# Image block with state-space scan, convolutions, attention and routed experts

A Trainium2 kernel in Tile, and a series of changes to it. Each change is traced through the code, then its result is given.

The state-space part runs as `parts` (b, n, h) of `NSTEP` = 16 steps, four values of `q` times four of `g`; in each step ScalarE makes `dA`, VectorE forms `dBu` from `dts` and `bs` and scans it into `hs`; once for each `q` TensorE sums four `hs` into `yp`. `scan` also issues work of the part before it (`before`), of the part behind it (`behind`) and of the next `n` (`group`), and `beat()` lets generators such as `convolutions` run between steps. All matmul outputs and the `dBu` tiles share tag `ps`: eight slots, one PSUM bank each. The parts are issued inside `tc.manual_schedule(engines=ALL)`, read here as keeping code order on each engine, semaphores between engines are generated from the accesses to each tile, and a slot passes on when every access of its tile is done.

## The inputs

The reference program's inputs, by name, type and shape:

~~~text
x: float32 [4, 256, 32, 32]
L0_conv_norm_w: float32 [256]
L0_conv_norm_b: float32 [256]
L0_conv_skip_scale: float32 [1]
L0_conv_m_inw: float32 [4, 256, 64]
L0_conv_m_convw: float32 [4, 128, 4]
L0_conv_m_convb: float32 [4, 128]
L0_conv_m_xpw: float32 [4, 36, 128]
L0_conv_m_dtw: float32 [4, 128, 4]
L0_conv_m_dtb: float32 [4, 128]
L0_conv_m_alog: float32 [4, 128, 16]
L0_conv_m_d: float32 [4, 128]
L0_conv_m_outw: float32 [4, 64, 128]
L0_conv_qdw_w: float32 [4, 64, 3]
L0_conv_qdw_b: float32 [4]
L0_conv_qpw_w: float32 [4, 4, 1]
L0_conv_qpw_b: float32 [4]
L0_conv_rdw_w: float32 [256, 1, 3]
L0_conv_rdw_b: float32 [256]
L0_conv_rpw_w: float32 [256, 256, 1]
L0_conv_rpw_b: float32 [256]
L0_conv_fdw_w: float32 [512, 1, 3]
L0_conv_fdw_b: float32 [512]
L0_conv_fpw_w: float32 [256, 512, 1]
L0_conv_fpw_b: float32 [256]
L0_conv_lc_w: float32 [256, 1, 3]
L0_conv_lc_b: float32 [256]
L0_conv_attn_inw: float32 [768, 256]
L0_conv_attn_inb: float32 [768]
L0_conv_attn_outw: float32 [256, 256]
L0_conv_attn_outb: float32 [256]
L0_conv_lgn_w: float32 [256]
L0_conv_lgn_b: float32 [256]
L0_conv_fc_w: float32 [256, 512]
L0_conv_fc_b: float32 [256]
L0_conv_dwc_w: float32 [256, 1, 3, 3]
L0_conv_dwc_b: float32 [256]
L0_conv_proj_w: float32 [256, 256]
L0_conv_proj_b: float32 [256]
L0_ffn_Wg: float32 [256, 8]
L0_ffn_bg: float32 [8]
L0_ffn_W1: float32 [8, 256, 1024]
L0_ffn_b1: float32 [8, 1024]
L0_ffn_W2: float32 [8, 1024, 256]
L0_ffn_b2: float32 [8, 256]
~~~

## The kernel

This version passes the check below. Parts that the changes do not touch are left out, as marked.

~~~python
from contextlib import ExitStack
import concourse.bass as bass
import concourse.tile as tile
from concourse import mybir
from concourse.bass import ds, ts
from concourse.masks import make_identity
from concourse._compat import with_exitstack
F32 = mybir.dt.float32
AF = mybir.ActivationFunctionType
ALU = mybir.AluOpType
AX = mybir.AxisListType
P = 128
C = 256
NC2 = C // P
HH = WW = 32
N = HH * WW
HALF = 512
NB, DM, DIN, DS, DTR, KC = 4, 64, 128, 16, 4, 4
NHEAD, HD = 8, 32
NE, DFF = 8, 1024
NHC = DFF // P
LEFT = KC - 1
_VECS = [
# ... lines 24 to 29 left out
_AT = {}
# ... lines 31 to 34 left out
NCOL = _ncol
SPAN, INVERSE, ADDED = 1e18, 1e12, 1e-19
LATE, LATEST = 4, 3
LOG_EXP = "natural_log_exp_and_others"
@with_exitstack
def kernel_body(ctx: ExitStack, tc: tile.TileContext, *args):
    nc = tc.nc
    B = args[0].shape[0]
    fpool = ctx.enter_context(tc.tile_pool(name="flag", bufs=1))
    sums = fpool.tile([P, 2, B * 4], F32, name="sums")
    bad = fpool.tile([1, 1], mybir.dt.int32, name="bad")
# ... lines 46 to 79 left out
):
    nc = tc.nc
    shifted = sums is None
    B = x.shape[0]
    cpool = ctx.enter_context(tc.tile_pool(name="consts", bufs=1))
    psum = ctx.enter_context(tc.tile_pool(name="psum", bufs=8, space=bass.MemoryType.PSUM))
    def ps_tile(name):
        return psum.tile([P, HALF], F32, tag="ps", name=name)
    dram = ctx.enter_context(tc.tile_pool(name="x1_dram", bufs=1, space=bass.MemoryType.DRAM))
    XL = [dram.tile([P, NC2, N], F32, name=f"XL_{b}") for b in range(B)]
    V = cpool.tile([P, NCOL], F32, name="V")
    nc.scalar.dma_start(V, vecs)
    def col(name, i=0, rows=slice(0, P)):
        at = _AT[name] + i
        return V[rows, at : at + 1]
    ident = cpool.tile([P, P], F32, name="ident")
    make_identity(nc, ident)
    ones_mean = cpool.tile([P, P], F32, name="ones_mean")
    nc.gpsimd.memset(ones_mean, 1.0 / C)
    eps6 = cpool.tile([P, 1], F32, name="eps6")
    nc.gpsimd.memset(eps6, 1e-6)
    eps5 = cpool.tile([P, 1], F32, name="eps5")
    nc.gpsimd.memset(eps5, 1e-5)
    eps11 = cpool.tile([P, 1], F32, name="eps11")
    nc.gpsimd.memset(eps11, 1e-11)
    added = cpool.tile([P, 1], F32, name="added")
    nc.gpsimd.memset(added, ADDED)
    one = cpool.tile([P, 1], F32, name="one")
# ... lines 108 to 112 left out
    with tc.tile_pool(name="w_conv", bufs=1) as wp, tc.tile_pool(
        name="act8", bufs=8
    ) as act8, tc.tile_pool(name="act4", bufs=7) as act4, tc.tile_pool(
        name="act2", bufs=17
    ) as act2, tc.tile_pool(name="steps", bufs=2) as actd, tc.tile_pool(
        name="steps4", bufs=6
    ) as acts, tc.tile_pool(name="rows", bufs=3) as actc, tc.tile_pool(
        name="small", bufs=1
    ) as small, tc.tile_pool(
        name="spread", bufs=2, space=bass.MemoryType.DRAM
    ) as spread:
        XN = {}
        def place_xn(b):
            xn = XN[b] = act8.tile([P, NC2, N + LEFT], F32, tag="a8", name=f"xn_{b}")
            nc.gpsimd.memset(xn[:, :, 0:LEFT], 0.0)
            for c in range(NC2):
                nc.sync.dma_start(xn[:, c, LEFT:], x[b, ts(c, P), :])
        place_xn(0)
        later = []
        def load(ap, name, eng=None):
            t = wp.tile(list(ap.shape), F32, name=name)
            if eng is None:
                later.append((t, ap))
            else:
                eng.dma_start(t, ap)
            return t
# ... lines 139 to 144 left out
        qdwT_s = wp.tile([P, NC2 * 3 * NB + 32 - NB], F32, name="qdwT_s")
        qpwT_s = wp.tile([P, C], F32, name="qpwT_s")
        qdw_b = wp.tile([P, 1], F32, name="qdw_b")
# ... lines 148 to 150 left out
        wqkT_s = wp.tile([P, NC2, 4, P], F32, name="wqkT_s")
        qk_b = wp.tile([P, 4], F32, name="qk_b")
        vb = wp.tile([P, NC2], F32, name="vb")
        ob = wp.tile([P, NC2], F32, name="ob")
        prb = wp.tile([P, NC2], F32, name="prb")
        fcm = wp.tile([P, 2 * NC2, 1], F32, name="fcm")
        fcb = wp.tile([P, NC2], F32, name="fcb")
# ... lines 158 to 232 left out
        GD, GS = DIN // 32, DS // 4
        states = [ts(i, 32) for i in range(4)]
        quads = wp.tile([P, 32], F32, name="quads")
        nc.vector.tensor_reduce(quads, ident.rearrange("p (s g) -> p g s", s=4), AX.X, ALU.add)
        A = wp.tile([P, GD, NB, GS], F32, name="A")
        inwk = wp.tile([P, NC2, KC, DIN], F32, name="inwk")
        wdt = wp.tile([P, NB, DIN], F32, name="wdt")
        al = act4.tile([P, GD, NB * DS], F32, tag="a4", name="al")
# ... lines 241 to 243 left out
        dtw_s = act4.tile([DTR, NB, DIN], F32, tag="a4", name="dtw_s")
        nc.scalar.dma_start(dtw_s, dtwT)
        def weights():
            for n in range(NB):
# ... lines 248 to 254 left out
                )
                taps = ps(f"taps_{n}")
                nc.tensor.matmul(
                    taps, ones, diag.rearrange("p k d -> p (k d)"), start=True, stop=True
# ... lines 259 to 266 left out
            for n in range(NB):
                xp = ps(f"xpw_{n}")
                nc.tensor.transpose(xp[0:DTR, 0:P], xpwT_s[:, n, 0:DTR], ident)
                xpw = a2(f"xpw_s_{n}", DTR)
                nc.scalar.copy(xpw[:, 0:P], xp[0:DTR, 0:P])
                yield 1
                wd = ps(f"wd_{n}")
                nc.tensor.matmul(wd[:, 0:P], xpw[:, 0:P], dtw_s[:, n, :], start=True, stop=True)
                nc.scalar.copy(wdt[:, n, :], wd[:, 0:P])
# ... lines 276 to 285 left out
        def ps(name):
            return psum.tile([P, HALF], F32, tag="ps", name=name)
        def a8(name):
            return act8.tile([P, NC2, N], F32, tag="a8", name=name)
        def a8_padded(name):
            t = act8.tile([P, NC2, N + 2], F32, tag="a8", name=name)
            nc.gpsimd.memset(t[:, :, 0:1], 0.0)
            nc.gpsimd.memset(t[:, :, N + 1 : N + 2], 0.0)
            return t
        def a4(name):
            return act4.tile([P, N], F32, tag="a4", name=name)
        def a2(name, rows=P):
            return act2.tile([rows, HALF], F32, tag="a2", name=name)
        def half(h):
            return ts(h, HALF)
        loaded = [None]
        def log_exp():
            if loaded[0] != LOG_EXP:
                nc.scalar.preload_act_table_set(LOG_EXP)
                loaded[0] = LOG_EXP
        def root(r, var, eps, scale=1.0):
            log_exp()
            nc.scalar.activation(r, var, AF.Ln, bias=eps, scale=scale)
            nc.scalar.activation(r, r, AF.Exp, scale=-0.5)
        def product(name, w, co, chunks):
            out = ps(name)
            for ci, chunk in enumerate(chunks):
                nc.tensor.matmul(
                    out, w[:, ci, ts(co, P)], chunk, start=(ci == 0), stop=(ci == len(chunks) - 1)
                )
            return out
        def column_mean(name, chunks):
            out = ps(name)
            for ci, chunk in enumerate(chunks):
                nc.tensor.matmul(
                    out, ones_mean, chunk, start=(ci == 0), stop=(ci == len(chunks) - 1)
                )
            return out
        def in_turn(items, make, use, lag=2, every=1):
            made, lag = [], lag // every
            for at in range(len(items) + lag):
                if at >= lag:
                    use(items[at - lag], made[at - lag])
                if at < len(items):
                    made.append(make(items[at]))
                yield every
        CO_H = [(co, h) for co in range(NC2) for h in range(2)]
# ... lines 333 to 343 left out
        def edge(d):
            return slice(max(0, -d), HH - max(0, d)), slice(max(0, d), HH - max(0, -d))
        XM = {}
        def first_normalised():
            xn = XN[0]
            def part(c, h):
                return xn[:, c, ds(LEFT + h * HALF, HALF)]
# ... lines 351 to 377 left out
            def part(c, h):
                return xn[:, c, ds(LEFT + h * HALF, HALF)]
            yield 4
            def centre(h, mean):
                for c in range(NC2):
                    nc.vector.tensor_tensor(part(c, h), part(c, h), mean, ALU.subtract)
# ... lines 384 to 411 left out
        T = {}
        LEAD = 3
        NSTEP = GS * GD
        def where(n):
            return n // 2, slice((n % 2) * DM, (n % 2) * DM + DM)
        def project_u(b, n, h):
            c, rows = where(n)
            up = T[b, n, h, "up"] = ps(f"up_{b}_{n}_{h}")
            for k in range(KC):
                nc.tensor.matmul(
                    up, inwk[rows, c, k, :], XN[b][rows, c, ds(k + h * HALF, HALF)],
                    start=(k == 0), stop=(k == KC - 1),
                )
        def project_z(b, n, h):
            c, rows = where(n)
            zp = T[b, n, h, "zp"] = ps(f"zp_{b}_{n}_{h}")
            nc.tensor.matmul(
                zp, inwT_s[rows, c, ts(1, DIN)], XN[b][rows, c, ds(LEFT + h * HALF, HALF)],
                start=True, stop=True,
            )
        def copy_z(b, n, h):
            if h == 0:
                T[b, n, "z"] = a4(f"z_{b}_{n}")
            nc.scalar.copy(T[b, n, "z"][:, half(h)], T[b, n, h, "zp"])
        def silu(b, n):
            u = T[b, n, "u"] = a4(f"u_{b}_{n}")
            for h in range(2):
                nc.scalar.activation(
                    u[:, half(h)], T[b, n, h, "up"], AF.Silu, bias=col("convb", n)
                )
            for at in T.pop("z", []) + [(b, n, "z")]:
                nc.scalar.activation(T[at], T[at], AF.Silu)
            loaded[0] = None
            log_exp()
        def project_dt(b, n, h):
            dtp = T[b, n, h, "dtp"] = ps(f"dtp_{b}_{n}_{h}")
            nc.tensor.matmul(
                dtp, wdt[:, n, :], T[b, n, "u"][:, half(h)], start=True, stop=True
            )
# ... lines 451 to 458 left out
        def sum_dt(b, n, h, eng=nc.gpsimd):
            both = T[b, n, h, "dt"] = actd.tile([P, 2, HALF], F32, tag="dt", name=f"dt_{b}_{n}_{h}")
            eng.tensor_tensor(both[:, 0, :], T[b, n, h, "low"], T[b, n, h, "over"], ALU.add)
        def times_u(b, n, h, eng=nc.gpsimd):
            both = T[b, n, h, "dt"]
            eng.tensor_tensor(
                both[:, 1, :], both[:, 0, :], T[b, n, "u"][:, half(h)], ALU.mult
            )
        def spread_dt(b, n, h, g):
            t = T[b, n, h, "dts", g] = acts.tile(
                [P, 2, HALF], F32, tag="dts", name=f"dts_{b}_{n}_{h}_{g}"
            )
            for r in states:
                nc.sync.dma_start(t[r], T[b, n, h, "dt"][ts(g, 32)])
        def project_c(b, n, h):
            cp = T[b, n, h, "cp"] = ps(f"cp_{b}_{n}_{h}")
            nc.tensor.matmul(
                cp[0:DS], xpwT_s[:, n, DTR + DS :], T[b, n, "u"][:, half(h)], start=True, stop=True
            )
        def copy_c(b, n, h):
            c_rows = a2(f"c_{b}_{n}_{h}", DS)
            nc.scalar.copy(c_rows, T[b, n, h, "cp"][0:DS])
            cd = T[b, n, h, "cd"] = spread.tile([DS, HALF], F32, tag="cd", name=f"cd_{b}_{n}_{h}")
            nc.sync.dma_start(cd, c_rows)
        def spread_c(b, n, h, q):
            t = T[b, n, h, "cs", q] = actc.tile([P, HALF], F32, tag="cs", name=f"cs_{b}_{n}_{h}_{q}")
            for i, r in enumerate(states):
                s = 4 * q + i
                nc.sync.dma_start(t[r], T[b, n, h, "cd"][s : s + 1, :].to_broadcast([32, HALF]))
        def spread_b(b, n, h, q):
            bs = T[b, n, h, "bs", q] = ps(f"bs_{b}_{n}_{h}_{q}")
            for i, r in enumerate(states):
                s = DTR + 4 * q + i
                nc.tensor.matmul(
                    bs[r], xpwT_s[:, n, s : s + 1].to_broadcast([P, 32]),
                    T[b, n, "u"][:, half(h)], start=True, stop=True,
                )
        def decay(b, n, h, i):
            q, g = divmod(i, GD)
            dA = T[b, n, h, "dA", i] = a2(f"dA_{b}_{n}_{h}_{i}")
            nc.scalar.activation(
                dA, T[b, n, h, "dts", g][:, 0, :], AF.Exp, scale=A[:, g, n, q : q + 1]
            )
        def step(b, n, h, i):
            q, g = divmod(i, GD)
            dBu = ps(f"dBu_{b}_{n}_{h}_{i}")
            nc.vector.tensor_tensor(
                dBu, T[b, n, h, "dts", g][:, 1, :], T[b, n, h, "bs", q], ALU.mult
            )
            hs = T[b, n, h, "hs", i] = a2(f"hs_{b}_{n}_{h}_{i}")
            if h == 0 and i == 0:
                T[b, n, "last"] = small.tile([P, NSTEP], F32, tag="last", name=f"last_{b}_{n}", bufs=2)
            last = T[b, n, "last"][:, i : i + 1]
            nc.vector.tensor_tensor_scan(
                hs, T[b, n, h, "dA", i], dBu, 0.0 if h == 0 else last, ALU.mult, ALU.add
            )
            if h == 0:
                nc.gpsimd.tensor_copy(last, hs[:, HALF - 1 : HALF])
            nc.gpsimd.tensor_tensor(hs, hs, T[b, n, h, "cs", q], ALU.mult)
        def sums_of(b, n, h, q):
            if q == 0:
                T[b, n, h, "yp"] = ps(f"yp_{b}_{n}_{h}")
            for g in range(GD):
                nc.tensor.matmul(
                    T[b, n, h, "yp"][ts(g, 32)], quads, T[b, n, h, "hs", q * GD + g],
                    start=(q == 0), stop=(q == GS - 1),
                )
        def gather(b, n, h):
            y = T[b, n, h, "y"] = a2(f"y_{b}_{n}_{h}")
            nc.vector.scalar_tensor_tensor(
                y, T[b, n, "u"][:, half(h)], col("dskip", n), T[b, n, h, "yp"], ALU.mult, ALU.add
            )
            nc.gpsimd.tensor_tensor(y, y, T[b, n, "z"][:, half(h)], ALU.mult)
        def project_out(b, n, h):
            _, rows = where(n)
            op = T[b, n, h, "op"] = ps(f"op_{b}_{n}_{h}")
            nc.tensor.matmul(op[rows], moutT_s[:, n, :], T[b, n, h, "y"], start=True, stop=True)
        def add_skip(b, n, h):
            c, rows = where(n)
            if n == 0 and h == 0:
                XM[b] = a8_padded(f"xm_{b}")
            nc.vector.scalar_tensor_tensor(
                XM[b][rows, c, ds(1 + h * HALF, HALF)], XN[b][rows, c, ds(LEFT + h * HALF, HALF)],
                col("skip", 0, rows), T[b, n, h, "op"][rows], ALU.mult, ALU.add,
            )
        before = {
            1: [(sums_of, GS - 1)], 3: [(gather,)], 6: [(project_out,)], 8: [(add_skip,)],
        }
        behind = {
            0: [(project_dt,)], 2: [(softplus,)], 4: [(sum_dt,)], 5: [(times_u,)],
            10: [(spread_dt, 0)], 11: [(spread_dt, 1)], 13: [(spread_b, 0), (spread_dt, 2), (spread_c, 0)],
            14: [(spread_dt, 3)],
        }
        group = [
            {
                3: [(project_z, 0)], 5: [(copy_z, 0)], 6: [(project_z, 1)], 8: [(copy_z, 1)],
                9: [(project_u, 0)], 10: [(project_u, 1)], 12: [(silu,)],
            },
            {3: [(project_c, 0)], 5: [(copy_c, 0)], 7: [(project_c, 1)], 9: [(copy_c, 1)]},
        ]
        parts = [(b, n, h) for b in range(B) for n in range(NB) for h in range(2)]
        def first_part():
            u = T[0, 0, "u"] = a4("u_0_0")
            for h in range(2):
# ... lines 563 to 568 left out
                if h == 0:
# ... lines 570 to 572 left out
                    times_u(0, 0, 0, nc.vector)
                    for g in range(GD):
                        spread_dt(0, 0, 0, g)
            for h in range(2):
                project_c(0, 0, h)
                copy_c(0, 0, h)
            spread_c(0, 0, 0, 0)
            spread_b(0, 0, 0, 0)
            for h in range(2):
                project_z(0, 0, h)
                copy_z(0, 0, h)
            T["z"] = [(0, 0, "z")]
            for i in range(LEAD):
                decay(0, 0, 0, i)
        def scan(at, i, stop):
            b, n, h = parts[at]
            q, g = divmod(i, GD)
            if at > 0:
                for what, *args in before.get(i, ()):
                    if parts[at - 1] not in finished:
                        what(*parts[at - 1], *args)
            if at + 1 < len(parts):
                for what, *args in behind.get(i, ()):
                    if what is not spread_b or not stop:
                        what(*parts[at + 1], *args)
            nb, nn = (b, n + 1) if n + 1 < NB else (b + 1, 0)
            if nb < B:
                for what, *args in group[h].get(i, ()):
                    what(nb, nn, *args)
            if g == 1 and q + 1 < GS:
                spread_b(b, n, h, q + 1)
            if g == 0 and q + 1 < GS:
                spread_c(b, n, h, q + 1)
            if g == 1 and q > 0:
                sums_of(b, n, h, q - 1)
            ahead = i + LEAD
            if ahead < NSTEP:
                decay(b, n, h, ahead)
            elif at + 1 < len(parts) and not stop:
                decay(*parts[at + 1], ahead - NSTEP)
            step(b, n, h, i)
        finished = set()
        def finish_part(at):
            part = parts[at]
            finished.add(part)
            sums_of(*part, GS - 1)
            yield 1
            gather(*part)
            yield 2
            project_out(*part)
            yield 1
            add_skip(*part)
            yield 1
        def resume(at):
            spread_b(*parts[at], 0)
            for i in range(LEAD):
                decay(*parts[at], i)
        XM2 = {}
        def convolutions(b):
            xl = XM2[b] = a8_padded(f"xl_{b}")
            nc.sync.dma_start(xl[:, :, 1 : N + 1], XL[b])
            yield 4
            d = [a8(f"d4_{b}_{i}") for i in range(2)]
            for c in range(NC2):
                yield from depthwise3(d[0], c, xl, c, "fdw_w", c, col("fdw_b", c))
            while not T.get(("whole", b)):
                yield 1
            xm = XM.pop(b)
            qd, qs = ps(f"qd_{b}"), a2(f"qs_{b}")
            for k in range(3):
                for i in range(4):
                    h, c = divmod(i, 2)
                    nc.tensor.matmul(
                        qd[ts(i, 32)], qdwT_s[:, ds((3 * c + k) * NB, 32)],
                        xm[:, c, ds(k + h * HALF, HALF)],
                        start=(k == 0), stop=(k == 2),
                    )
                yield 1 if k else 0
            yield 1
            nc.scalar.activation(qs, qd, AF.Identity, bias=qdw_b)
            yield 1
            def gate(c):
                gp = []
                for h in range(2):
                    gp.append(ps(f"gp_{b}_{c}_{h}"))
                    r = ts(h, 64)
                    nc.tensor.matmul(
                        gp[h], qpwT_s[r, ts(c, P)], qs[r], start=True, stop=True
                    )
                return gp
# ... lines 663 to 679 left out
            def residual(at, r):
                co, h = at
                inner = xm[:, co, ds(1 + h * HALF, HALF)]
                nc.vector.scalar_tensor_tensor(inner, r, col("rpw_b", co), inner, ALU.add, ALU.add)
# ... lines 684 to 699 left out
            def mixed(at, r):
                co, h = at
                inner = xl[:, co, ds(1 + h * HALF, HALF)]
                nc.vector.scalar_tensor_tensor(inner, r, col("fpw_b", co), inner, ALU.add, ALU.add)
            yield from in_turn(
                CO_H, lambda at: product(
                    f"fp_{b}_{at[0]}_{at[1]}", fpwT_s, at[0],
                    [d[ci // 2][:, ci % 2, half(at[1])] for ci in range(4)],
                ), mixed, lag=2 if b == B - 1 else 4, every=1 if b == B - 1 else 2,
            )
            yield from prepared(b)
        def largest(b, g, q, k):
            each = small.tile([P, 4, N // P, 2], F32, tag="each", name=f"each_{b}_{g}")
            for i in range(4):
                r = ts(i, HD)
                for qt in range(N // P):
                    for h in range(2):
                        sp = ps(f"sp_{b}_{g}_{i}_{qt}_{h}")
                        nc.tensor.matmul(
                            sp, q[r, ts(qt, P)], k[r, half(h)], start=True, stop=True
# ... lines 720 to 723 left out
            mneg = small.tile([P, 4 * N // P, 1], F32, tag="mneg", name=f"mneg_{b}_{g}")
            nc.vector.tensor_reduce(
                mneg, each.rearrange("p i t h -> p (i t) h"), AX.X, ALU.min
            )
            tp = ps(f"mT_{b}_{g}")
            nc.tensor.transpose(tp[0 : 4 * N // P, 0:P], mneg.rearrange("p i a -> p (i a)"), ident)
            mT = small.tile([4 * N // P, P], F32, tag="mT", name=f"mT_{b}_{g}")
# ... lines 731 to 738 left out
        OT, XLOC, QKV = {}, {}, {}
        NK = N // P
        def prepared(b):
            xm2 = XM2[b]
            v8 = a8(f"v8_{b}").rearrange("p c (t x) -> p (c t) x", x=C)
            def values(t2):
                vp = ps(f"vp_{b}_{t2}")
                for t in range(2):
                    for ci in range(NC2):
# ... lines 748 to 772 left out
        def attention(b):
            v8, qk = QKV.pop(b)
            rows = [
                largest(b, g, qk[g][:, 0, :], qk[g][:, 1, :]) if shifted else None
                for g in range(2)
            ]
            yield 1
            steps = [(g, h, kt) for g in range(2) for h in range(2) for kt in range(NK)]
            def logits(g, h, kt):
                q, k = qk[g][:, 0, :], qk[g][:, 1, :]
                sts = [ps(f"st_{b}_{g}_{h}_{kt}_{i}") for i in range(4)]
                for i in range(4):
                    r = ts(i, HD)
                    nc.tensor.matmul(
                        sts[i], k[r, ts(kt, P)], q[r, half(h)], start=True, stop=not shifted
                    )
                    if shifted:
# ... lines 790 to 800 left out
            def sum_pair():
                kt, acc, es = pairs.pop()
                for i in range(4):
                    nc.tensor.matmul(
                        acc[ts(i, HD)], ones[:, 0:HD], es[i], start=(kt == 1), stop=(kt == NK - 1)
                    )
            def end_block(g, h, values, total):
                low, out = a2(f"low_{b}_{g}_{h}"), OT[b][g][:, half(h)]
                at = (2 * b + g) * 2 + h
                keep = [None, None] if shifted else [sums[:, i, at : at + 1] for i in range(2)]
                nc.scalar.activation(low, total, AF.Copy, accum_out=keep[0])
                nc.scalar.activation(low, low, AF.Ln, bias=added)
                nc.scalar.activation(low, low, AF.Exp, scale=-1.0, accum_out=keep[1])
                nc.vector.tensor_tensor(out, values, low, ALU.mult)
            for at, (g, h, kt) in enumerate(steps):
                es = ahead
                if at + 1 < len(steps):
                    ahead = logits(*steps[at + 1])
                if kt == 0:
                    accs = [ps(f"av_{b}_{g}_{h}_{w}") for w in range(2)]
                for i in range(4):
                    nc.tensor.matmul(
# ... lines 823 to 827 left out
                if kt % 2 == 0:
                    first = es
                else:
                    for i in range(4):
                        nc.vector.tensor_tensor(first[i], first[i], es[i], ALU.add)
                    pairs.append((kt, accs[1], first))
                    if ending:
                        end_block(*ending.pop())
                if kt == NK - 1:
                    ending.append((g, h, *accs))
                if at == len(steps) - 3:
                    T["attended", b] = True
                yield 1
            sum_pair()
            yield 1
            end_block(*ending.pop())
            yield 1
        def local(b):
            yield 3
            XLOC[b] = a8(f"xloc_{b}")
            for c in range(NC2):
                yield from depthwise3(XLOC[b], c, XM2[b], c, "lc_w", c, col("lc_b", c))
            del XM2[b]
        XC = {}
        def pace(b, ticks):
            if b == B - 1:
                T["pace",] = ticks
        def inverse_deviation(name, xc, alone):
            r = a4(f"r_{name}")
            def squares(h):
                sq = [a2(f"sq_{name}_{h}_{c}") for c in range(NC2)]
                for c in range(NC2):
                    nc.scalar.activation(sq[c], xc[:, c, half(h)], AF.Square)
                return sq
            if alone:
# ... lines 863 to 870 left out
                yield 1
            else:
                for h in range(2):
                    sq = squares(h)
# ... lines 875 to 883 left out
        def joined(b):
            xloc, oT = XLOC.pop(b), OT.pop(b)
            pace(b, PACE["product"])
            xglo = a8(f"xglo_{b}")
# ... lines 888 to 899 left out
            yield from in_turn(
# ... lines 901 to 904 left out
                lambda at, r: nc.scalar.activation(
                    xc[:, at[0], half(at[1])], r, AF.Identity, bias=fcb[:, at[0] : at[0] + 1]
                ), lag=3 if b < B - 2 else 2,
            )
            T["joining", b] = True
# ... lines 910 to 918 left out
        def around(b):
            xc = XC.pop(b)
            mv = small.tile([P, NC2, 2], F32, tag="mv", name=f"mv_{b}")
            for c in range(NC2):
                st = small.tile([P, 2, 6], F32, tag="bn", name=f"bn_{b}_{c}", bufs=2)
# ... lines 924 to 927 left out
            rs = small.tile([P, NC2, 2], F32, tag="rs", name=f"rs_{b}")
# ... lines 929 to 937 left out
            for c in range(NC2):
                xz.append(
                    act4.tile([P, HH, WW], F32, tag="a4", name=f"xz_{b}_{c}")
# ... lines 941 to 950 left out
                for k in (0, 1, 2, 3, 5, 6, 7, 8):
                    acc = xi[:, c, :].rearrange("p (i j) -> p i j", j=WW)
                    (to_i, at_i), (to_j, at_j) = (edge(d - 1) for d in divmod(k, 3))
                    nc.vector.scalar_tensor_tensor(
                        acc[:, to_i, to_j], xz[c][:, at_i, at_j], col("dwc_w", 9 * c + k),
                        acc[:, to_i, to_j], ALU.mult, ALU.add,
                    )
                    yield 1 if k % 2 else 0
        def sent_off(b):
            xc = XC.pop(b)
            if b == B - 2:
                yield 6
            def centre(h, mean):
                for c in range(NC2):
                    nc.vector.tensor_tensor(
                        xc[:, c, half(h)], xc[:, c, half(h)], mean, ALU.subtract
                    )
# ... lines 968 to 976 left out
            def residual(at, r):
                co, h = at
                inner = xr[:, co, half(h)]
                nc.vector.scalar_tensor_tensor(
                    inner, r, prb[:, co : co + 1], inner, ALU.add, ALU.add
                )
# ... lines 983 to 989 left out
            for ticks in experts.dispatch(
                b, xr, act8.tile(experts.XR, F32, tag="a8", name=f"XR_{b}"), root,
# ... lines 992 to 998 left out
        def tiles():
            order = [(s, i) for s, n in enumerate(experts.SERIES) for i in range(n)]
            order = order[: len(order) - LATE]
            got, xs, tables = {}, {}, experts.tables
            def temp(name, shape):
                return act2.tile(shape, F32, tag="a2", name=name)
            experts.count_up(0, temp)
            yield 5
            def known(n):
                return experts.counted >= B - 3 + order[n][0]
            def sent(n):
                return T.get(("sent", B - 3 + order[n][0]))
            tables_of = set()
            def table(n):
                tables_of.add(n)
                if order[n][1] == 0:
                    tables.append(experts.series(order[n][0], temp))
            def load(n):
# ... lines 1017 to 1020 left out
                else:
                    w = [
                        acts.tile([P, N], F32, tag="dts", name=f"w_{n}_{k}") for k in range(3)
                    ] + [actd.tile([P, N], F32, tag="dt", name=f"w_{n}_3")]
                    w1, w2 = w[0:2], [v.rearrange("p (k c) -> p k c", c=C) for v in w[2:4]]
                b2_s = actc.tile([P, C], F32, tag="cs", name=f"b2_{n}") if n else a2("b2_0")[:, 0:C]
                got[n] = experts.load(s, i, tables[s], w1, w2, b2_s)
            def rows(n):
                s, i = order[n]
                xs[n] = act4.tile([P, 2, experts.ROW], F32, tag="a4", name=f"xs_{n}")
                experts.rows(s, i, tables[s], xs[n])
            def front(n):
                s, i = order[n]
                got[n] += experts.front(
                    n, i, tables[s], xs.pop(n),
                    act4.tile([P, NC2, experts.T], F32, tag="a4", name=f"xT_{n}"),
                )
            def ahead(n, at):
                if n == len(order):
                    return
                if n in got and len(got[n]) > 4:
                    return
                if n in xs and n in got and at >= 5:
                    front(n)
                    return
                if known(n) and n not in tables_of:
                    table(n)
                if n not in xs and sent(n):
                    rows(n)
                if n not in got and known(n):
                    load(n)
            for n in range(len(order)):
                while n not in got or len(got[n]) == 4:
                    ahead(n, NHC)
                    yield 4
                if order[n] in ((0, 2), (1, 2)):
                    experts.count_up(order[n][0] + 1, temp)
                while not T.get(("scanned",)):
                    yield 1
                while T.get(("hold",)):
                    T["held",] = True
                    yield 1
                hs = act8.tile([P, NHC, experts.T], F32, tag="a8", name=f"hs_{n}")
                for at, _ in enumerate(experts.tile(
                    n, got[n], hs, act4.tile([P, 2, C], F32, tag="a4", name=f"ys_{n}")
# ... lines 1066 to 1071 left out
        ALL = {
# ... lines 1073 to 1077 left out
        def start(*what):
            running.extend([tick, w] for w in what)
# ... lines 1080 to 1089 left out
        def drain():
            while running:
                beat()
        def one_by_one(*what):
            for w in what:
                yield from w
        def behind_flag(flag, what):
            while not T.get(flag):
                yield 1
            yield from what
        def flagged(what, *flag):
            yield from what
            T[flag] = True
        def until(*flag):
            while not T.get(flag):
                beat()
        def whole(b):
            T["whole", b] = True
        PARTS = 2 * NB
        PACE = {
            "convolutions": 1.4, "product": 2, "norm": 1.1, "taps": 0.67, "routing": 1.2, "rows": 1
        }
        with tc.manual_schedule(engines=ALL):
# ... lines 1113 to 1116 left out
            for b in range(B):
                for p in range(PARTS):
                    at = b * PARTS + p
                    stop = b > 0 and p == PARTS // 2 - 1 or at == len(parts) - 1
                    if b == 0 and p == 1:
                        start(later_weights())
                    if b == 0 and p == 2:
                        start(normalised(1))
                    if b > 0 and p == 0:
                        start(convolutions(b - 1))
                    if at == len(parts) - 1:
                        start(tiles())
                    for i in range(NSTEP):
                        scan(at, i, stop)
                        if b > 0 and p == 0 and i == 9:
                            whole(b - 1)
                        beat()
                    if b > 0 and p == PARTS // 2 - 1:
                        drain()
                        start(
                            one_by_one(attention(b - 1), joined(b - 1)), finish_part(at),
                            one_by_one(
                                local(b - 1), *([around(b - 2)] if b > 1 else []),
                                *([normalised(b + 1)] if 1 < b < B - 1 else []),
                            ),
# ... lines 1142 to 1166 left out
    if not shifted:
        with tc.tile_pool(name="judge", bufs=1) as jp:
            most = jp.tile([P, 1], F32, name="most")
# ... lines 1170 to 1177 left out
def queue_behind(tc, ins, other):
    tc.add_manual_dep(
        ins.ins, other.ins.name,
        mybir.DependencyInfo(mybir.DependencyClass.NoSync, mybir.DependencyReason.DATA),
        reason="order of one queue",
    )
class Experts:
    T = 256
    SERIES = (8, 8, 23)
    NT = N // P
    ROW = C + 4
    XR = [P, NT, ROW]
    def __init__(self, ctx, tc, psum, B, b1, ident, eps5, ones_mean, Wg, bg, W1, W2, b2, out):
# ... lines 1191 to 1194 left out
        T, NT = self.T, self.NT
        NTOK = self.NTOK = B * N
        self.NTILE = NTOK * 2 // T + NE - 1
        PITCH = self.PITCH = NTOK + T
        self.SPARE = NE * PITCH
        md = ctx.enter_context(
            tc.tile_pool(name="moe_dram", bufs=1, space=bass.MemoryType.DRAM)
        )
        self.XS = md.tile([self.SPARE + T, self.ROW], F32, name="XS")
        self.Y = md.tile([NTOK + T, C], F32, name="Y")
        m0 = self.m0 = ctx.enter_context(tc.tile_pool(name="moe0", bufs=1))
        blank = self.blank = m0.tile([P, T // P, self.ROW], F32, name="blank")
# ... lines 1207 to 1215 left out
        Wg_s = m0.tile([P, NC2, NE], F32, name="Wg_s")
        nc.gpsimd.dma_start(Wg_s, Wg)
        bg_s = self.bg_s = m0.tile([P, NE], F32, name="bg_s")
        nc.gpsimd.dma_start(bg_s, bg.partition_broadcast(P))
        gm = psum.tile([P, HALF], F32, tag="ps", name="gm")
# ... lines 1221 to 1224 left out
        Wg_c = self.Wg_c = m0.tile([P, NC2, NE], F32, name="Wg_c")
        for c in range(NC2):
            nc.vector.tensor_tensor(Wg_c[:, c, :], Wg_s[:, c, :], gm[:, 0:NE], ALU.subtract)
        def numbers(name, pattern, base, multiplier=0):
            t = m0.tile([P, NT, NE], F32, name=name)
            nc.gpsimd.iota(
                t, pattern, base=base, channel_multiplier=multiplier,
                allow_small_or_imprecise_dtypes=True,
            )
            return t
        self.num = numbers("num", [[0, NT], [1, NE]], -NE)
        self.region = numbers("region", [[0, NT], [PITCH, NE]], 0)
        self.every = m0.tile([P, P], F32, name="every")
        nc.gpsimd.memset(self.every, 1.0)
        self.before = m0.tile([P, P], F32, name="before")
# ... lines 1240 to 1243 left out
        self.follows = m0.tile([P, NE, NT], F32, name="follows")
        nc.gpsimd.memset(self.follows, 1.0)
        nc.gpsimd.memset(self.follows[:, :, 0:1], 0.0)
        self.count = m0.tile([P, NE, B + 1], F32, name="count")
# ... lines 1248 to 1254 left out
        self.apart = m0.tile([P, 1], F32, name="apart")
        self.blank_rows(self.SPARE)
    def blank_rows(self, at):
        ins = self.nc.scalar.dma_start(
            self.XS[ds(at, self.T), :].rearrange("(n p) c -> p n c", p=P), self.blank
        )
        for other in self.sent + self.read:
            self.tc.declare_no_dep(ins.ins, other.ins, reason="no two share a row")
        self.sent.append(ins)
    def blank_ends(self):
        nc, B = self.nc, self.B
        ends = self.m0.tile([P, NE, 1], mybir.dt.int32, name="ends_i")
# ... lines 1267 to 1295 left out
    def all_e(self, a):
        return a.to_broadcast([P, self.NT, NE])
    def s3(self, name):
        return self.m0.tile([P, self.NT, NE], F32, tag=name, name=name)
    def s1(self, name):
        return self.m0.tile([P, self.NT, 1], F32, tag=name, name=name)
    def dispatch(self, b, X1, XR, root, log_exp):
        nc, tc, psum, m0, NT = self.nc, self.tc, self.psum, self.m0, self.NT
        s1, s3, all_e = self.s1, self.s3, self.all_e
        def bank(name):
            return psum.tile([P, HALF], F32, tag="ps", name=name)
        mv = m0.tile([P, NT, 2], F32, tag="mv", name=f"mv_{b}")
        for t2 in range(NT // 2):
# ... lines 1309 to 1319 left out
            for t in (2 * t2, 2 * t2 + 1):
                st = m0.tile([P, 6], F32, tag="st", name=f"st_{b}_{t}", bufs=3)
# ... lines 1322 to 1358 left out
        W = NT * NE
# ... lines 1360 to 1380 left out
        tot = m0.tile([P, NE, NT], F32, tag="tot", name=f"tot_{b}")
        nc.vector.tensor_copy(tot, cp[:, W : 2 * W].rearrange("p (t e) -> p e t", e=NE))
        upto = m0.tile([P, NE, NT], F32, tag="upto", name=f"upto_{b}")
# ... lines 1384 to 1388 left out
        acc = m0.tile([P, NE, NT], F32, tag="acc", name=f"acc_{b}")
# ... lines 1390 to 1403 left out
        to = m0.tile([P, 2, NT], mybir.dt.int32, tag="to", name=f"to_{b}", bufs=2)
# ... lines 1405 to 1426 left out
    def follow(self, ins, others, reason):
        kind = mybir.DependencyInfo(
            mybir.DependencyClass.Sync, mybir.DependencyReason.DATA
        )
        for other in others:
            self.tc.add_manual_dep(ins.ins, other.ins.name, kind, reason=reason)
# ... lines 1433 to 1445 left out
    def tiles_of(self, temp, name, rows, steps):
        nc, K = self.nc, self.NTOK // self.T
        nc.vector.tensor_tensor(steps, rows.to_broadcast([P, NE, K]), steps, ALU.is_gt)
        ntile = temp(f"ntile_{name}", [P, 1, NE])
        nc.vector.tensor_reduce(ntile.rearrange("p a e -> p e a"), steps, AX.X, ALU.add)
        return ntile
    def table(self, temp, keep, name, n, ntile, which, done=None):
# ... lines 1453 to 1459 left out
        S = [P, n, NE]
# ... lines 1461 to 1478 left out
        table = self.m0.tile([P, 2, n], mybir.dt.int32, name=f"table_{name}")
# ... lines 1480 to 1484 left out
    def kept(self, name, shape):
        return self.m0.tile(shape, F32, name=name)
    def series(self, s, temp):
# ... lines 1488 to 1502 left out
        if last:
            self.used = self.m0.tile([P, 1], mybir.dt.int32, name="used")
# ... lines 1505 to 1516 left out
    def run(self, tables):
        tc, nc, n = self.tc, self.nc, self.SERIES[-1]
        s = len(self.SERIES) - 1
        with tc.tile_pool(name="moe2", bufs=2) as m2:
# ... lines 1521 to 1524 left out
            def whole_tile(i):
                j = self.NTILE - n + i
                w1 = m2.tile([P, NC2, DFF], F32, tag="w1", name=f"w1_{j}")
                w2 = m2.tile([P, NHC, C], F32, tag="w2", name=f"w2_{j}")
                got = self.load(
                    s, i, tables[s], [w1], [w2], m2.tile([P, C], F32, tag="b2", name=f"b2_{j}")
                )
                xs = m2.tile([P, 2, self.ROW], F32, tag="xs", name=f"xs_{j}")
                self.rows(s, i, tables[s], xs)
                got += self.front(
                    j, i, tables[s], xs, m2.tile([P, NC2, self.T], F32, tag="xT", name=f"xT_{j}")
                )
                for _ in self.tile(
                    j, got, m2.tile([P, NHC, self.T], F32, tag="hs", name=f"hs_{j}"),
                    m2.tile([P, 2, C], F32, tag="ys", name=f"ys_{j}"),
# ... lines 1540 to 1566 left out
    def load(self, s, i, table, w1, w2, b2_s):
# ... lines 1568 to 1583 left out
        b1_s = self.m0.tile([P, 1, NHC], F32, tag="b1", name=f"b1_{s}_{i}", bufs=2)
# ... lines 1585 to 1591 left out
    def front(self, j, i, table, xs, xT):
        nc, psum, m0, T = self.nc, self.psum, self.m0, self.T
        expert, _ = table
        xp = psum.tile([P, HALF], F32, tag="ps", name=f"xp_{j}")
# ... lines 1596 to 1599 left out
        late = m0.tile([P, 2, 1], F32, tag="late", name=f"late_{j}", bufs=2)
# ... lines 1601 to 1603 left out
        wgt = m0.tile([P, 2, 1], F32, tag="wgt", name=f"wgt_{j}", bufs=4)
        nc.vector.tensor_tensor(wgt, late, xs[:, :, C + 2 : C + 3], ALU.mult)
        nc.vector.tensor_tensor(wgt, wgt, xs[:, :, C + 1 : C + 2], ALU.add)
        dest = m0.tile([P, 2, 1], mybir.dt.int32, tag="dest", name=f"dest_{j}", bufs=4)
        nc.vector.tensor_copy(dest, xs[:, :, C : C + 1])
        return [xT, wgt, dest]
    def tile(self, j, got, hs, ys):
        nc, psum, T = self.nc, self.psum, self.T
        w1, w2, b2_s, b1_s, xT, wgt, dest = got
        for k2 in range(NHC // 2):
            hp = psum.tile([P, 2, T], F32, tag="ps", name=f"h_{j}_{k2}")
            for i in range(2):
                k = 2 * k2 + i
                for c in range(NC2):
                    nc.tensor.matmul(
                        hp[:, i, :], w1(c, k), xT[:, c, :], start=(c == 0), stop=(c == NC2 - 1)
                    )
            for i in range(2):
                k = 2 * k2 + i
                nc.scalar.activation(hs[:, k, :], hp[:, i, :], AF.Gelu, bias=b1_s[:, 0, k : k + 1])
            yield
        yp = psum.tile([P, HALF], F32, tag="ps", name=f"y_{j}")
        for t in range(2):
            for k in range(NHC):
                nc.tensor.matmul(
                    yp[:, ts(t, C)], hs[:, k, ts(t, P)], w2(k), start=(k == 0), stop=(k == NHC - 1)
                )
                if k % 4 == 3:
                    yield
        nc.vector.tensor_tensor(
            ys, yp[:, 0 : 2 * C].rearrange("p (t c) -> p t c", t=2),
            b2_s.rearrange("p (a c) -> p a c", a=1).to_broadcast([P, 2, C]), ALU.add,
        )
        for t in range(2):
            nc.vector.tensor_scalar(ys[:, t, :], ys[:, t, :], wgt[:, t, :], None, ALU.mult)
        added = []
        for t in range(2):
            if t:
                nc.gpsimd.memset(self.apart, 0.0)
            ins = nc.gpsimd.indirect_dma_start(
                out=self.Y[:, :],
                out_offset=bass.IndirectOffsetOnAxis(ap=dest[:, t, :], axis=0),
                in_=ys[:, t, :], in_offset=None, compute_op=ALU.add,
            )
            for other in added:
                self.tc.declare_no_dep(ins.ins, other.ins, reason="no two share a row")
            self.follow(ins, self.added, "a row may be added to by both")
            added.append(ins)
        self.added = added
    def bring_back(self, b, m2):
        nc, NT = self.nc, self.NT
        y = m2.tile([P, NT, C], F32, tag="yy", name=f"yy_{b}", bufs=self.B)
# ... lines 1656 to 1660 left out
        o = m2.tile([P, NC2, N], F32, tag="o", name=f"o_{b}")
        for h in range(2):
            for c in range(NC2):
                op = self.psum.tile([P, HALF], F32, tag="ps", name=f"op_{b}_{c}_{h}")
# ... lines 1665 to 1679 left out
    def T(w):
        return w.T.reshape(-1, P, w.shape[0]).transpose(1, 0, 2)
    def vec(v):
        return v.reshape(-1, P).T
    def taps(w):
        t = w.reshape(w.shape[0] // P, P, -1)
        return t.transpose(1, 0, 2).reshape(P, -1)
# ... lines 1687 to 1739 left out
def kernel(**inputs):
# ... lines 1741 to 1746 left out
    for name, a in _layout(inputs).items():
        a = _np.ascontiguousarray(a)
        arrays[f"in_{name}_dram"] = a
        args.append(
            nc.dram_tensor(
# ... lines 1752 to 1755 left out
    args.append(nc.dram_tensor("out_0_dram", (shape[0], C, N), F32, kind="ExternalOutput").ap())
# ... lines 1757 to 1761 left out
~~~

## The check

Each version is built for the chip and then run in the instruction-level simulator with its race detector on. The run must end, and the outputs must be finite and agree with the reference within bounds. A version can fail by a data race (a PSUM bank conflict among them), a semaphore race, a deadlock, NaN or inf, wrong values, a read of memory that it has not written, or a refusal by the build. The simulator fills memory that was never written with NaN and refuses most reads of bytes that still belong to an earlier tile. Tile gives a tile its slot at its first write; tiles of one tag take their slots in the order in which the code first writes them, while other ready work may be reordered; a deadlock over slots is found when the kernel is built.

## Change 1, to the kernel above

~~~diff
--- before.py
+++ after.py
@@ -499,12 +499,16 @@
             nc.scalar.activation(
                 dA, T[b, n, h, "dts", g][:, 0, :], AF.Exp, scale=A[:, g, n, q : q + 1]
             )
+        def inflow(b, n, h, i):
+            q, g = divmod(i, GD)
+            dBu = T[b, n, h, "bs", q] if g == GD - 1 else ps(f"dBu_{b}_{n}_{h}_{i}")
+            T[b, n, h, "dBu", i] = dBu
+            nc.vector.tensor_tensor(
+                dBu, T[b, n, h, "dts", g][:, 1, :], T[b, n, h, "bs", q], ALU.mult
+            )
         def step(b, n, h, i):
             q, g = divmod(i, GD)
-            dBu = ps(f"dBu_{b}_{n}_{h}_{i}")
-            nc.vector.tensor_tensor(
-                dBu, T[b, n, h, "dts", g][:, 1, :], T[b, n, h, "bs", q], ALU.mult
-            )
+            dBu = T.pop((b, n, h, "dBu", i))
             hs = T[b, n, h, "hs", i] = a2(f"hs_{b}_{n}_{h}_{i}")
             if h == 0 and i == 0:
                 T[b, n, "last"] = small.tile([P, NSTEP], F32, tag="last", name=f"last_{b}_{n}", bufs=2)
@@ -584,6 +588,7 @@
             T["z"] = [(0, 0, "z")]
             for i in range(LEAD):
                 decay(0, 0, 0, i)
+            inflow(0, 0, 0, 0)
         def scan(at, i, stop):
             b, n, h = parts[at]
             q, g = divmod(i, GD)
@@ -610,6 +615,10 @@
                 decay(b, n, h, ahead)
             elif at + 1 < len(parts) and not stop:
                 decay(*parts[at + 1], ahead - NSTEP)
+            if i + 1 < NSTEP:
+                inflow(b, n, h, i + 1)
+            elif at + 1 < len(parts) and not stop:
+                inflow(*parts[at + 1], 0)
             step(b, n, h, i)
         finished = set()
         def finish_part(at):
@@ -627,6 +636,7 @@
             spread_b(*parts[at], 0)
             for i in range(LEAD):
                 decay(*parts[at], i)
+            inflow(*parts[at], 0)
         XM2 = {}
         def convolutions(b):
             xl = XM2[b] = a8_padded(f"xl_{b}")
~~~

The `dBu` product moves out of `step` into `inflow`, issued one step ahead, and the last product of each group of `GD` steps is written over the `bs` tile it reads. Two things are to be checked: whether every other read of `T[b, n, h, "bs", q]` precedes that overwrite, and whether every `step`, also after `resume`, finds a `dBu` made from written `dts` and `bs`.

`T[b, n, h, "bs", q]` is written by the four matmuls of `spread_b` and read by `inflow` for `g` = 0 to 3. `GD` is 4, so `g == GD - 1` is the last of them in VectorE's order. It writes each result at the element it read, and only the scan in `step` reads the tile afterwards.

`step` pops what `inflow` made one step earlier. At `i` = 3, 7, 11 `inflow` takes `bs` 1, 2, 3, spread at `i` = 1, 5, 9. At `i` = 15 it takes the next part's `dts` 0 and `bs` 0, spread at 10 and 13. Where `stop` skips this, `resume` issues `spread_b`, the decays and `inflow`; `first_part` serves the first part.

Slots remain. At `i` = 6 `bs` 1, `bs` 2, `dBu` 6, `yp`, `op` and `zp` stand; at `i` = 10 `bs` 2 and 3, `dBu` 10, `yp` and two `up`. The kernel holds six there too, and `dBu` 7 and 11 take no new slot. No step of `scan` holds more than six, which leaves two slots for the two `fp` products that `in_turn` keeps in `convolutions`, where `lag // every` is 2.

Verdict: it passes the check.

Result: the version passed the check.

## Change 2, on top of change 1

~~~diff
--- before.py
+++ after.py
@@ -550,8 +550,8 @@
         }
         behind = {
             0: [(project_dt,)], 2: [(softplus,)], 4: [(sum_dt,)], 5: [(times_u,)],
-            10: [(spread_dt, 0)], 11: [(spread_dt, 1)], 13: [(spread_b, 0), (spread_dt, 2), (spread_c, 0)],
-            14: [(spread_dt, 3)],
+            10: [(spread_dt, 0)], 11: [(spread_dt, 1)], 13: [(spread_dt, 2), (spread_c, 0)],
+            14: [(spread_b, 0), (spread_dt, 3)],
         }
         group = [
             {
@@ -592,6 +592,8 @@
         def scan(at, i, stop):
             b, n, h = parts[at]
             q, g = divmod(i, GD)
+            if g == 2 and q + 1 < GS:
+                spread_b(b, n, h, q + 1)
             if at > 0:
                 for what, *args in before.get(i, ()):
                     if parts[at - 1] not in finished:
@@ -604,8 +606,6 @@
             if nb < B:
                 for what, *args in group[h].get(i, ()):
                     what(nb, nn, *args)
-            if g == 1 and q + 1 < GS:
-                spread_b(b, n, h, q + 1)
             if g == 0 and q + 1 < GS:
                 spread_c(b, n, h, q + 1)
             if g == 1 and q > 0:
~~~

The `spread_b` call for the next `q` moves from `g == 1` to the top of `scan` at `g == 2`, and the next part's first `spread_b` moves from step 13 to 14. Two things are to be checked: whether the eight slots of tag `ps` free in the new order of first writes, and whether each `bs` is written before the `inflow` that reads it.

`spread_b` for `q + 1` now opens `scan` at `i` = 2, 6 and 10. At `i` = 6 it finds `bs` 1, `dBu` 6 and `yp`; `bs` 2, then `op` from `project_out` and `zp` from `project_z` make six, and the product for step 7 goes over `bs` 1. At `i` = 10 `bs` 2, `dBu` 10, `yp` and one `up` stand, and `bs` 3 and the second `up` make six. The version it starts from holds six at both steps. Two slots remain for the two `fp` products that `in_turn` keeps in `convolutions`, where `lag // every` is 2. At `i` = 14 `bs` 3, `dBu` 14, `yp` and the next `bs` 0 are four. A later first write shortens the life of `bs`.

`inflow` first reads `bs` 1, 2, 3 at `i` = 3, 7, 11, one step after the matmuls. The overwrite at `i` = 2, 6, 10 goes to `bs` of the current `q`. The next part's `bs` 0 is spread at 14 and read at 15; with `stop`, `resume` does both.

Verdict: it passes the check.

Result: the version passed the check.

## Change 3, on top of change 1

~~~diff
--- before.py
+++ after.py
@@ -501,8 +501,7 @@
             )
         def inflow(b, n, h, i):
             q, g = divmod(i, GD)
-            dBu = T[b, n, h, "bs", q] if g == GD - 1 else ps(f"dBu_{b}_{n}_{h}_{i}")
-            T[b, n, h, "dBu", i] = dBu
+            dBu = T[b, n, h, "dBu", i] = ps(f"dBu_{b}_{n}_{h}_{i}")
             nc.vector.tensor_tensor(
                 dBu, T[b, n, h, "dts", g][:, 1, :], T[b, n, h, "bs", q], ALU.mult
             )
~~~

The last product of each group of `GD` steps now goes to a `ps` tile of its own instead of over the `bs` tile. Two things are to be checked: whether the eight slots of tag `ps` still hold every tile live while `inflow` runs one step ahead, and whether each first write waits only on readers that can run before it.

`inflow` for step `i + 1` is issued before `step(b, n, h, i)`, so two `dBu` tiles overlap. In part (1, 1, 0) at `i` = 6 the tag holds `bs` 1, `bs` 2 from `i` = 5, `dBu` 6, `yp` opened by `sums_of` at `i` = 5, `op` from `project_out` and `zp` from `project_z`: six. `convolutions(0)` runs between the steps; it waits for `whole(0)`, set at `i` = 9 of `p` = 0, and `drain()` ends it behind `p` = 3, so this is the one part with `h` = 0 whose step 6 its products can meet. With `lag=4` and `every=2` its `in_turn` has two `fp` products standing before the first `mixed`; the exact tick lies in lines left out. These fill `bufs=8`, and `dBu` 7 is the ninth.

The Trainium skill's PSUM page calls the VectorE and ScalarE queues strict FIFO, and the manual schedule fills them in code order. `dBu` 7 is a VectorE write. `bs` 1 ends with that very instruction. `bs` 2, `dBu` 6, `yp`, `op` and both `fp` need VectorE work behind it.

`zp` needs `copy_z` at `i` = 8 on ScalarE, behind the `decay` of step 10. That `decay` first writes an `a2` tile that follows `hs` 6 in its tag, and `hs` 6 is written by `step` 6, behind `dBu` 7. No holder can leave.

Verdict: it deadlocks.

Result: the version deadlocked.

~~~text
DeadlockException: Deadlock detected!
Tile dBu_1_1_0_7_2971 (needed by I-2972, InstTensorTensor from kernel.py::505) is waiting for a slot of tag 'ps' of pool 'psum' (bufs=8); all of that tag's slots are held by bs_1_1_0_1_2877, bs_1_1_0_2_2942, dBu_1_1_0_6_2954, fp_0_0_0_2919, fp_0_0_1_2960, op_1_0_1_2965, yp_1_1_0_2947, zp_1_2_1_2967.
Tile dts_1_1_1_2_3084 (needed by I-3085, InstDMACopy from kernel.py::472) is waiting for a slot of tag 'dts' of pool 'steps4' (bufs=6); all of that tag's slots are held by dts_1_1_0_0_2763, dts_1_1_0_1_2778, dts_1_1_0_2_2810, dts_1_1_0_3_2834, dts_1_1_1_0_3034, dts_1_1_1_1_3052.
If the tiles on a line above must be live at the same time, raise bufs= for their tag or give some of them another tag.
  line 1766, in kernel: with _tile.TileContext(nc) as tc:
~~~

## Change 4, to the kernel above

~~~diff
--- before.py
+++ after.py
@@ -546,8 +546,8 @@
         }
         behind = {
             0: [(project_dt,)], 2: [(softplus,)], 4: [(sum_dt,)], 5: [(times_u,)],
-            10: [(spread_dt, 0)], 11: [(spread_dt, 1)], 13: [(spread_b, 0), (spread_dt, 2), (spread_c, 0)],
-            14: [(spread_dt, 3)],
+            10: [(spread_dt, 0)], 11: [(spread_dt, 1)], 13: [(spread_dt, 2), (spread_c, 0)],
+            14: [(spread_b, 0), (spread_dt, 3)],
         }
         group = [
             {
~~~

The `spread_b` call that prepares the next part's first `bs` tile moves from step 13 to step 14 in `behind`, ahead of `spread_dt` 3. Two things are to be checked: whether the tiles of tag `ps` still find a freed slot in the new order of first writes, and whether `bs` 0 of the next part is written before its first `step` reads it.

At `i` = 13 `scan` now holds `bs` 3, `yp` and `dBu` 13 in tag `ps`; at `i` = 14 `bs` 3, `yp`, the next part's `bs` 0 and `dBu` 14, four of eight. The kernel already holds six at `i` = 6: `bs` 1, `bs` 2, `yp`, `op`, `zp` and `dBu` 6. In the order of first writes `bs` 0 moves behind `dBu` 13. That tile's only reader is the `tensor_tensor_scan` of the same `step`, so its slot comes back without any help from `bs` 0.

The four matmuls of `spread_b` at `i` = 14 write the four slices of `states`, 32 rows each over 512 columns, so the whole tile is filled. Their operand `T[b, n, "u"]` comes from `first_part` or from `silu`, issued at `i` = 12 of an earlier part with `h` = 0. The first reader is `step` 0 of the next part, two `scan` calls later, and it waits on those matmuls. `spread_dt` 3 stays at 14, as a DMA from `nc.sync`. With `stop`, the test `what is not spread_b` still skips the call and `resume` makes it.

Verdict: it passes the check.

Result: the version passed the check.

## Change 5, to the kernel above

~~~diff
--- before.py
+++ after.py
@@ -587,6 +587,8 @@
         def scan(at, i, stop):
             b, n, h = parts[at]
             q, g = divmod(i, GD)
+            if g == 2 and q + 1 < GS:
+                spread_b(b, n, h, q + 1)
             if at > 0:
                 for what, *args in before.get(i, ()):
                     if parts[at - 1] not in finished:
~~~

A `spread_b` call for `q + 1` is added at the top of `scan` at `g == 2`, while the one at `g == 1` stays. Two things are to be checked: whether the `bs` tile whose entry in `T` is replaced gives back its `ps` slot without any later reader, and whether every `step` of `q + 1` reads a `bs` tile with all four blocks written.

Both calls assign `T[b, n, h, "bs", q + 1]`, the first at `i` = 1, 5, 9 and the second at `i` = 2, 6, 10. Between them the only reader of a `bs` tile that `scan` issues is the `step` with `g` = 1, which takes `bs` of the current `q`. The replaced tile is thus touched by its four matmuls alone, and its slot comes back when they are done.

At the top of `i` = 6 `bs` 1, `yp` and the two `bs` 2 tiles make four. The matmuls of the replaced one stand ahead of all that follow on TensorE, so its slot comes back without VectorE or ScalarE. Then `bs` 1, `bs` 2, `yp`, `op`, `zp` and `dBu` 6 stand: six, as in the kernel, with two slots left for the two `fp` products `in_turn` keeps in `convolutions`.

`step` of `q + 1` first reads at `i` = 4, 8, 12, two steps after the replacement, through the new entry. `states` has four slices of 32 rows, so the second call's matmuls fill all 128 rows over 512 columns, each with `start=True`. `bs` 0 keeps its one call in `behind`.

Verdict: it passes the check.

Result: the version passed the check.

## Change 6, on top of change 2

~~~diff
--- before.py
+++ after.py
@@ -606,6 +606,8 @@
             if nb < B:
                 for what, *args in group[h].get(i, ()):
                     what(nb, nn, *args)
+            if g == 1 and q + 1 < GS:
+                spread_b(b, n, h, q + 1)
             if g == 0 and q + 1 < GS:
                 spread_c(b, n, h, q + 1)
             if g == 1 and q > 0:
~~~

The `spread_b` call at `g == 1` is put back after the `group` calls, in addition to the one at the top of `scan` at `g == 2`. Two things are to be checked: whether the eight slots of tag `ps` serve both `bs` tiles of one `q` in the order of first writes, and whether every `inflow` of `q + 1` uses one fully written `bs` tile.

At `i` = 5 `spread_b` writes a first `bs` 2 beside `bs` 1, `dBu` 5, `yp` and the coming `dBu` 6: five tiles. At the top of `i` = 6 it writes a second one. The first has four matmuls as its only accesses, and they stand ahead on TensorE, so its slot comes back without VectorE or ScalarE. Then `bs` 1, the second `bs` 2, `dBu` 6, `yp`, `op` and `zp` stand: six, and the product for step 7 goes over `bs` 1. At `i` = 9 `bs` 2, the first `bs` 3, `dBu` 9, `dBu` 10, `yp` and one `up` are six; at `i` = 10 the second `up` replaces a `dBu` in the count. Two slots stay free for the two `fp` products of `in_turn`.

`inflow` first looks up `bs` `q + 1` at `i` = 3, 7, 11, after the entry was replaced at 2, 6, 10. All four products of `q + 1` therefore use the second tile, filled by four matmuls of 32 rows each. The overwrite at `g == GD - 1` reads and writes that same tile.

Verdict: it passes the check.

Result: the version passed the check.

## Change 7, on top of change 1

~~~diff
--- before.py
+++ after.py
@@ -501,8 +501,7 @@
             )
         def inflow(b, n, h, i):
             q, g = divmod(i, GD)
-            dBu = T[b, n, h, "bs", q] if g == GD - 1 else ps(f"dBu_{b}_{n}_{h}_{i}")
-            T[b, n, h, "dBu", i] = dBu
+            dBu = T[b, n, h, "dBu", i] = ps(f"dBu_{b}_{n}_{h}_{i}")
             nc.vector.tensor_tensor(
                 dBu, T[b, n, h, "dts", g][:, 1, :], T[b, n, h, "bs", q], ALU.mult
             )
@@ -592,6 +591,8 @@
         def scan(at, i, stop):
             b, n, h = parts[at]
             q, g = divmod(i, GD)
+            if g == 2 and q + 1 < GS:
+                spread_b(b, n, h, q + 1)
             if at > 0:
                 for what, *args in before.get(i, ()):
                     if parts[at - 1] not in finished:
~~~

Every product in `inflow` gets a `ps` tile of its own, and a second `spread_b` call for `q + 1` is added at the top of `scan` at `g == 2`. Two things are to be checked: whether eight slots of tag `ps` suffice for the `dBu` and `bs` tiles in their order of first writes, and whether `inflow` reads a fully written `bs` after its entry is replaced.

`inflow` for step 7 is issued at `i` = 6, ahead of `step` 6. In part (1, 1, 0) the tag then holds `bs` 1, the second `bs` 2 from the top of `scan`, `dBu` 6, `yp`, `op` from `project_out` and `zp` from `project_z`. `convolutions(0)` issues its products between the steps, from `whole(0)` at `i` = 9 of `p` = 0 to `drain()` behind `p` = 3, so this is the one part with `h` = 0 whose step 6 its products can meet; its `in_turn` with `lag=4`, `every=2` has two `fp` products waiting for `mixed`, at a tick that lines left out decide. Eight slots are taken and `dBu` 7 is the ninth.

`dBu` 7 is a VectorE write, and the manual schedule keeps code order. `bs` 1 ends with this instruction; `bs` 2, `dBu` 6, `yp`, `op` and both `fp` end with VectorE work behind it. `zp` ends with `copy_z` at `i` = 8, on ScalarE behind the `decay` of step 10. That `decay` first writes an `a2` tile that must follow `hs` 6, which `step` 6 writes behind `dBu` 7. The circle is closed.

The replaced `bs` 2 has only its four matmuls and gives its slot back; `inflow` would read the full second tile at `i` = 7, a step never reached.

Verdict: it deadlocks.

Result: the version deadlocked.

~~~text
DeadlockException: Deadlock detected!
Tile dBu_1_1_0_7_3131 (needed by I-3132, InstTensorTensor from kernel.py::505) is waiting for a slot of tag 'ps' of pool 'psum' (bufs=8); all of that tag's slots are held by bs_1_1_0_1_3041, bs_1_1_0_2_3120, dBu_1_1_0_6_3109, fp_0_0_0_3074, fp_0_0_1_3115, op_1_0_1_3125, yp_1_1_0_3102, zp_1_2_1_3127.
Tile dts_1_1_1_2_3249 (needed by I-3250, InstDMACopy from kernel.py::472) is waiting for a slot of tag 'dts' of pool 'steps4' (bufs=6); all of that tag's slots are held by dts_1_1_0_0_2913, dts_1_1_0_1_2928, dts_1_1_0_2_2960, dts_1_1_0_3_2984, dts_1_1_1_0_3199, dts_1_1_1_1_3217.
If the tiles on a line above must be live at the same time, raise bufs= for their tag or give some of them another tag.
  line 1768, in kernel: with _tile.TileContext(nc) as tc:
~~~
